# A change to a kernel

A Trainium2 kernel in raw Bass. Each change is traced through the code before it is run; then its result is given, and at the end why.

## The inputs

From the reference program:

~~~python
kernel_name = 'mk_early_fusion_embed_d1_tok_img1024_r4_794f15'
~~~

The reference program's inputs, by name, type and shape:

~~~text
x: float32 [16, 3, 96, 96]
x_txt: int32 [16, 32]
L0_tok_W: float32 [256, 768]
L0_tok_b: float32 [256]
L0_txt_weight_l: float32 [32000, 128]
L0_txt_weight_r: float32 [128, 256]
L0_attn_W_q: float32 [256, 1024]
L0_attn_W_k: float32 [256, 1024]
L0_attn_W_v: float32 [256, 1024]
L0_attn_W_gate: float32 [256, 1024]
L0_attn_b_gate: float32 [1024]
L0_attn_W_o: float32 [1024, 256]
L0_ffn_Wg: float32 [256, 8]
L0_ffn_W1: float32 [8, 256, 512]
L0_ffn_b1: float32 [8, 512]
L0_ffn_W2: float32 [8, 512, 256]
L0_ffn_b2: float32 [8, 256]
~~~

## The kernel

This version passes the check below. Parts that the changes do not touch are left out, as marked.

~~~python
from contextlib import ExitStack
import numpy as np
import concourse.bass as bass
from concourse import mybir
F32 = mybir.dt.float32
F32R = mybir.dt.float32r
I32 = mybir.dt.int32
U32 = mybir.dt.uint32
ALU = mybir.AluOpType
ACT = mybir.ActivationFunctionType
AX_X = mybir.AxisListType.X
P = 128
B, NP, NT = 16, 36, 32
T = NP + NT
TOK = B * T
D, PD = 256, 768
KE = 128
VOCAB = 32000
H, DK = 16, 64
HP = H // 2
E, FH = 8, 512
DC, PC, FC = D // P, PD // P, FH // P
HALF = TOK // 2
GB = 4
G = B // GB
GT = GB * T
# ... lines 27 to 34 left out
RT = -(-TOK // P)
DUP = RT * P - TOK
PICKS = 2
A = PICKS * RT
NB = (PICKS * TOK - E) // P + E
BN = -(-TOK // P)
XQ = -(-HALF // P)
XTAIL = HALF - (XQ - 1) * P
EARLY_W = 3
def build(nc, x_idx, patches, w_tok, b_tok, w_l, w_r, w_attn, w_o, w_gate, w_ffn, b_ffn, out, xrows):
    with ExitStack() as ctx:
# ... lines 46 to 48 left out
        def sb(name, shape, dt=F32, at=None):
            c = cursor if at is None else at
            t = nc.alloc_sbuf_tensor_at(name, shape, dt, offset=c[0])
            c[0] += -(-int(np.prod(shape[1:])) * 4 // 32) * 32
            assert c[0] <= nc.sbuf_usable_end
            return t
        hT = sb("hT", [P, DC, TOK])
# ... lines 56 to 58 left out
        oT = sb("oT", [P, HP, TOK])
        wo = sb("wo", [P, HP, D])
        end_o = cursor[0]
        causal = sb("causal", [P, 2, GT])
        causal_bits = sb("causal_bits", [P, 2, GT], U32)
        first = sb("first", [P, HALF])
        ident = sb("ident", [P, P])
        mean_w = sb("mean_w", [P, P])
        ones = sb("ones", [P, 1])
        eps = sb("eps", [P, 1])
        warm = sb("warm", [P, 1])
        btok = sb("btok", [P, DC])
        u_ok = sb("u_ok", [P, B])
        ok_col = sb("ok_col", [P, 1])
        ok_sum = sb("ok_sum", [1, 1], I32)
        wg = sb("wg", [P, DC, E])
# ... lines 75 to 81 stand in the diff
        row_no = sb("row_no", [P, PICKS, RT])
        ones_e = sb("ones_e", [P, E])
        spare_no = sb("spare_no", [P, 1])
        lgT = sb("lgT", [E, TOK])
        lg = sb("lg", [P, RT, E])
        pr = sb("pr", [P, RT, E])
        top = sb("top", [P, RT, 8])
        topi = sb("topi", [P, RT, 8], U32)
        topf = sb("topf", [P, RT, 8])
        rs = sb("rs", [P, 3, RT])
        idx_i = sb("idx_i", [P, G], I32)
# ... lines 93 to 107 left out
        kU = [sb(f"kU{i}", [P, TOK]) for i in range(2)]
        ln_end = cursor[0]
        qA = [sb(f"qA{i}", [P, TOK]) for i in range(2)]
        vb = [sb(f"vb{i}", [P, B, P]) for i in range(2)]
        pb = [sb(f"pb{i}", [P, 2, GT]) for i in range(2)]
# ... lines 113 to 118 left out
        over = [start_w]
        w1 = sb("w1", [P, E, 2 * WF], at=over)
        assert EARLY_W * 2 * WF * 4 <= start - start_w
        bias = sb("bias", [P, E, FH + D], at=over)
        xrow = sb("xrow", [P, 2, XQ, D], at=over)
        hrow = sb("hrow", [P, 2, XQ, D], at=over)
        cursor[0] = max(cursor[0], over[0])
        over = [start_o]
        share = sb("share", [P, PICKS, RT], at=over)
        share_hi = sb("share_hi", [P, PICKS, RT], F32R, at=over)
        share_lo = sb("share_lo", [P, PICKS, RT], F32R, at=over)
# ... lines 130 to 136 stand in the diff
        pos_i = sb("pos_i", [P, A], I32, at=over)
        place_of = sb("place_of", [P, A], at=over)
        border = sb("border", [P, A], at=over)
        in_block = sb("in_block", [P, A, NB], at=over)
        at_place = sb("at_place", [P, A, P], F32R, at=over)
        entry = sb("entry", [P, A, 3, NB], F32R, at=over)
# ... lines 143 to 145 left out
        gather_u = sb("gather_u", [P, NB], U32, at=over)
        scatter_u = sb("scatter_u", [P, NB], U32, at=over)
# ... lines 148 to 158 left out
        xc = sb("xc", [P, 2, DC, HALF])
        std = sb("std", [P, 2, HALF])
        vT = nc.alloc_sbuf_tensor_at("vT", [P, TOK], F32, offset=at_xc)
        over = [start]
# ... lines 163 to 169 left out
        ps = ctx.enter_context(nc.psum_tensor("ps", [P, 8, 512], F32))
        def slot(k, n=GT):
            return ps[:, 2 * k:2 * k + 2, 0:n]
        def half(t, c, lead=()):
            return t[(slice(None),) + lead + (slice(c * HALF, (c + 1) * HALF),)].rearrange(
                "p (j n) -> p j n", j=2)
        def banks(t):
            return t.rearrange("p (j n) -> p j n", j=2)
        def squares(c):
# ... lines 179 to 184 stand in the diff
        s_const = sem("s_const")
        s_gt_mm, s_gt = sem("s_gt_mm"), sem("s_gt")
        s_patch_mm, s_text_mm, s_emb, s_txt = sem("s_patch_mm"), sem("s_text_mm"), sem("s_emb"), sem("s_txt")
        s_mean, s_xc, s_sq, s_var, s_std = sem("s_mean"), sem("s_xc"), sem("s_sq"), sem("s_var"), sem("s_std")
        s_rstd, s_xn, s_xnhi, s_xnlo = sem("s_rstd"), sem("s_xn"), sem("s_xnhi"), sem("s_xnlo")
# ... lines 190 to 193 left out
        s_vt, s_vmm, s_v, s_pmm, s_p, s_omm, s_o = (sem(n) for n in ("s_vt", "s_vmm", "s_v", "s_pmm", "s_p", "s_omm", "s_o"))
        s_okcol, s_okmm, s_ok, s_way = sem("s_okcol"), sem("s_okmm"), sem("s_ok"), sem("s_way")
        s_womm, s_h2 = sem("s_womm"), sem("s_h2")
        s_rows_mm, s_rows, s_xrows, s_hrows = sem("s_rows_mm"), sem("s_rows"), sem("s_xrows"), sem("s_hrows")
        s_lgmm, s_lgt, s_lgtok, s_prob, s_exps = (sem(n) for n in ("s_lgmm", "s_lgt", "s_lgtok", "s_prob", "s_exps"))
        s_pick, s_count, s_share, s_off, s_place, s_entry, s_tabmm, s_owner, s_tab = (
            sem(n) for n in ("s_pick", "s_count", "s_share", "s_off", "s_place", "s_entry", "s_tabmm", "s_owner", "s_tab"))
# ... lines 201 to 208 left out
        def early(n, count):
            return isinstance(n, int) and n < count
# ... lines 211 to 215 left out
        def _(sp):
# ... lines 217 to 225 left out
            for hp in range(HP):
# ... lines 227 to 229 left out
                if hp == 1:
                    sp.dma_start(wo[:], w_o).then_inc(s_wo, 16)
                    sp.dma_start(wg[:], w_gate).then_inc(s_wg, 16)
# ... lines 233 to 236 left out
            with sp.If(in_range < P):
                with sp.Fori(0, HP) as hp:
# ... lines 239 to 242 left out
            sp.wait_ge(s_o, 4 * HP)
            sp.dma_start(w1[:, EARLY_W:], w_ffn[EARLY_W:].rearrange("e p n -> p e n")).then_inc(s_experts, 16)
            sp.dma_start(bias[:], b_ffn.to_broadcast([P, E * (FH + D)])).then_inc(s_bias, 16)
            def rows(dram, t, c, done):
                at = c * HALF
# ... lines 248 to 255 stand in the diff
            sp.wait_ge(s_xrows, 64)
            sp.wait_ge(s_hrows, 80)
            sp.wait_ge(s_added, 16 * NB)
        def three(pe, outs, pairs):
            for n, dst in enumerate(outs):
                for i, (shi, slo, mhi, mlo) in enumerate(pairs):
# ... lines 262 to 266 left out
        def _(pe):
# ... lines 268 to 277 left out
            def embed_text(c):
                if c == 0:
                    pe.wait_ge(s_const, 5)
                    pe.wait_ge(s_gath, 16 * G)
                    for g in range(G):
                        last = pe.transpose(ps[:, 7, g * P:(g + 1) * P], gath[:, g, :], ident[:])
                    last.then_inc(s_gt_mm, 1)
                    pe.wait_ge(s_gt, 1)
                    pe.wait_ge(s_wr, 32)
                for m in range(DC):
# ... lines 288 to 306 stand in the diff
                                         start=(m == 0), stop=(m == DC - 1))
                last.then_inc(s_var, 1)
            def project(hp, par, mat, c):
                k = proj_slot(hp, mat, c)
                pairs = [(whi[par][:, mat, m, :], wlo[par][:, mat, m, :],
                          [half(xnhi, c, (m,))[:, j, :] for j in range(2)],
                          [half(xnlo, c, (m,))[:, j, :] for j in range(2)]) for m in range(DC)]
                three(pe, [ps[:, 2 * k + j, 0:GT] for j in range(2)], pairs).then_inc(s_proj, 1)
            def first_projections():
# ... lines 316 to 320 left out
                pe.wait_ge(s_std, 2)
# ... lines 322 to 326 left out
            def projections(hp, par):
                pe.wait_ge(s_wlo, hp + 1)
                pe.wait_ge(s_qraw, 2 * hp)
                pe.wait_ge(s_vt, 2 * hp)
# ... lines 331 to 349 left out
            def turn_values(hp, g):
                pe.wait_ge(s_vt, 2 * hp + 1 + g // 2)
                if not (early(hp, 1) and g == 0):
                    pe.wait_ge(s_v, 4 * hp + g)
                for b in range(GB):
# ... lines 355 to 369 stand in the diff
                pe.wait_ge(s_p, 4 * a + g + 1)
                pe.wait_ge(s_v, 4 * a + g + 1)
                if not (early(a, 1) and g == 0):
                    pe.wait_ge(s_o, 4 * a + g)
                for b in range(GB):
                    for h in range(2):
                        last = pe.matmul(ps[DK * h:DK * (h + 1), 7, b * T:(b + 1) * T],
                                         vb[par][0:T, GB * g + b, DK * h:DK * (h + 1)],
                                         pb[g % 2][0:T, h, b * T:(b + 1) * T], start=True, stop=True)
                last.then_inc(s_omm, 1)
            def pair_step(hp, par):
                projections(hp, par)
                for g in range(G):
                    turn_values(hp, g)
                    if g + 1 < G:
                        pair_scores(hp - 1, 1 - par, g + 1)
                    mix(hp - 1, 1 - par, g)
            embed_patches(0)
# ... lines 388 to 397 stand in the diff
            pair_step(1, 1)
            with pe.Fori(2, HP, 2) as i:
                pair_step(i, 0)
                pair_step(i + 1, 1)
# ... lines 402 to 409 stand in the diff
                    pe.wait_ge(s_gdone, hp + 1)
                    for mat in range(MATS):
                        pe.wait_ge(s_gread, 4 * hp + mat + 1)
                        for c in range(2):
                            for j in range(2):
                                for m in range(DC):
                                    w = wraw[0][:, (mat * DC + m) * P:(mat * DC + m + 1) * P]
                                    last = pe.matmul(ps[:, 2 * c + j, 0:GT], w, half(gx, c, (m,))[:, j, :],
                                                     start=(m == 0), stop=(m == DC - 1))
                        last.then_inc(s_gproj, 1)
                    with pe.Fori(0, T) as d:
                        pe.wait_ge(s_gterm, T * hp + d + 1)
                        for c in range(2):
                            for j in range(2):
                                last = pe.matmul(ps[:, 2 * c + j, 0:GT], head_sum[:], half(gprod, c)[:, j, :],
                                                 start=True, stop=True)
                        last.then_inc(s_gbc, 1)
            pe.wait_ge(s_ok, 1)
# ... lines 428 to 452 stand in the diff
                    for m in range(DC):
                        t0 = (0 if src is xc else c * HALF) + q * P
                        cols = src[:, c, m, t0:t0 + w] if src is xc else src[:, m, t0:t0 + w]
# ... lines 456 to 472 stand in the diff
                if not early(b, 2):
                    pe.wait_ge(s_xt, b - 1)
                for m in range(DC):
                    last = pe.transpose(ps[:, 7 * par, m * P:(m + 1) * P], xg[par][:, m * P:(m + 1) * P], ident[:])
# ... lines 477 to 498 left out
            def down(b, par):
                e = expert_of(b)
                pe.wait_ge(s_hr, b + 1)
                if not early(b, 2):
# ... lines 503 to 507 left out
                last.then_inc(s_dn, 1)
            def block_step(b, par):
                up(b + 1, 1 - par)
# ... lines 511 to 536 stand in the diff
                    pe.wait_ge(s_entry, a // RT + 1)
                last = pe.matmul(ps[:, 6, 0:3 * NB], at_place[:, a, :], entry[:, a].rearrange("p v b -> p (v b)"),
                                 start=(a == 0), stop=(a == A - 1))
# ... lines 540 to 545 stand in the diff
            up(1, 1)
            turn_x(2, 0)
            turn_h(0, 0)
# ... lines 549 to 561 left out
        def _(act):
            def embed_patches(c):
                act.wait_ge(s_patch_mm, c + 1)
                for m in range(DC):
                    last = act.activation(
                        hT[:, m, c * HALF:(c + 1) * HALF].rearrange("p (b t) -> p b t", t=T)[:, :, 0:NP],
# ... lines 568 to 581 stand in the diff
            def split_pair(hp, par, wload):
                act.wait_ge(s_wload[par], wload)
                if not early(hp, 2):
                    act.wait_ge(s_proj, 2 * MATS * (hp - 1))
                act.activation(whi[par][:].rearrange("p a b n -> p (a b n)"), wraw[par][:, 0:WA], ACT.Copy)
                act.activation(bneg[par][:], wraw[par][:, WA:WA + 1], ACT.Copy, scale=-1.0).then_inc(s_whi, 1)
            def evacuate_gate(hp, par, c):
# ... lines 589 to 591 left out
                if not early(hp, 1):
# ... lines 593 to 598 left out
                act.activation(u_g[:, tok].rearrange("p (b t) -> p b t", t=T)[:, :, 1:T],
                               e_g[:, tok].rearrange("p (b t) -> p b t", t=T)[:, :, 1:T],
                               ACT.Copy, bias=1.0).then_inc(s_u, 1)
            def evacuate_q(hp, c):
# ... lines 603 to 605 left out
                act.activation(half(qraw, c), slot(proj_slot(hp, QUERY, c)), ACT.Copy).then_inc(s_qraw, 1)
            def evacuate_vt(hp, c):
# ... lines 608 to 610 left out
                act.activation(half(vT, c), slot(proj_slot(hp, VALUE, c)), ACT.Copy).then_inc(s_vt, 1)
            def evacuate_v(hp, par, g):
# ... lines 613 to 615 left out
                act.activation(vb[par][0:T, GB * g:GB * (g + 1), :].rearrange("p b n -> p (b n)"), ps[0:T, 6, :], ACT.Copy).then_inc(s_v, 1)
            def evacuate_o(a, g):
                act.wait_ge(s_omm, 4 * a + g + 1)
                act.activation(oT[:, bass.ds(a, 1), g * GT:(g + 1) * GT], ps[:, 7:8, 0:GT], ACT.Copy).then_inc(s_o, 1)
            def pair_step(hp, par, wload, tail=False):
# ... lines 621 to 633 left out
                for g in range(G):
                    evacuate_v(hp, par, g)
                    evacuate_o(hp - 1, g)
            act.wait_ge(s_const, 4)
            load_table(ACT.Sqrt)
            act.wait_ge(s_wr, 32)
# ... lines 640 to 653 stand in the diff
            split_pair(1, 1, 16)
            evacuate_q(0, 1)
            evacuate_vt(0, 1)
            evacuate_v(0, 0, 0)
            pair_step(1, 1, 32)
            with act.Fori(2, HP - 2, 2) as i:
                pair_step(i, 0, 8 * i + 16)
                pair_step(i + 1, 1, 8 * i + 32)
            pair_step(HP - 2, 0, 16 * (HP // 2))
            pair_step(HP - 1, 1, 0, tail=True)
            for g in range(G):
                evacuate_o(HP - 1, g)
            def general():
                with act.Fori(0, HP) as hp:
                    act.wait_ge(s_gw, 16 * hp + 16)
                    act.wait_ge(s_gdone, hp + 1)
                    act.activation(bneg[0][:], wraw[0][:, WA:WA + 1], ACT.Copy, scale=-1.0).then_inc(s_gset, 1)
# ... lines 671 to 679 left out
            def rows(n, t, c, banks3, tail):
                act.wait_ge(s_rows_mm, n + 1)
                act.activation(t[:, c, 0:4].rearrange("p (a q) d -> p a (q d)", a=2),
                               ps[:, banks3:banks3 + 2, :], ACT.Copy)
                act.activation(t[0:XTAIL, c, 4], ps[0:XTAIL, tail, 0:D], ACT.Copy).then_inc(s_rows, 1)
            def relu(b, par):
                act.wait_ge(s_th, b + 1)
                if not early(b, 2):
                    act.wait_ge(s_dn, b - 1)
                act.activation(hr[par][:], ps[:, 3 + par, :], ACT.Relu).then_inc(s_hr, 1)
            def scale(b, par):
                act.wait_ge(s_yb, b + 1)
                if not early(b, 2):
                    act.wait_ge(s_added, 16 * b - 16)
# ... lines 694 to 714 stand in the diff
            relu(0, 0)
            relu(1, 1)
            scale(0, 0)
# ... lines 718 to 728 left out
        def _(dve):
            links = [0]
            def link(ins):
                links[0] += 1
                ins.then_inc(s_link, 1)
                dve.wait_ge(s_link, links[0])
            dve.wait_ge(s_idx_in, 16)
            link(dve.tensor_copy(idx_f[:], idx_i[:]))
            link(dve.tensor_scalar(idx_n[:], idx_f[:], 0.0, float(VOCAB), ALU.is_lt, ALU.mult))
            link(dve.tensor_tensor(idx_f[:], idx_f[:], idx_n[:], ALU.add))
            dve.tensor_scalar(idx_u[:], idx_f[:], 0.0, float(VOCAB - 1), ALU.max, ALU.min).then_inc(s_idx, 1)
# ... lines 740 to 742 left out
            def embed_text(c):
                dve.wait_ge(s_text_mm, c + 1)
                for m in range(DC):
                    last = dve.tensor_copy(
# ... lines 747 to 773 stand in the diff
            def decay(hp, par):
                for c in range(2):
                    dve.wait_ge(s_u, 2 * hp + c + 1)
                    if not early(hp, 1):
                        dve.wait_ge(s_a, 4 * hp - 2 + 2 * c)
                    dve.tensor_tensor_scan(U[:, c * HALF:(c + 1) * HALF], u_g[:, c * HALF:(c + 1) * HALF], first[:],
                                           1.0, ALU.mult, ALU.add).then_inc(s_scan, 1)
                    dve.wait_ge(s_scan, 2 * hp + c + 1)
                    dve.wait_ge(s_proj, proj_done(hp, KEY, c))
                    if c == 0 and not early(hp, 2):
                        dve.wait_ge(s_pmm, 4 * hp - 4)
                    dve.tensor_tensor(half(kU[par], c), slot(proj_slot(hp, KEY, c)), half(U, c), ALU.mult).then_inc(s_ku, 1)
                dve.wait_ge(s_uok, hp + 1)
                dve.scalar_tensor_tensor(u_ok[:], U[:].rearrange("p (b t) -> p b t", t=T)[:, :, T - 1], U_LIMIT,
                                         u_ok[:], ALU.is_le, ALU.mult).then_inc(s_uok, 1)
            def invert(hp, g):
# ... lines 790 to 800 stand in the diff
                mask(hp - 1, 0)
                for g in range(3):
                    invert(hp, g)
                mask(hp - 1, 1)
                invert(hp, 3)
                mask(hp - 1, 2)
# ... lines 807 to 818 stand in the diff
            decay(0, 0)
            for g in range(G):
                invert(0, g)
            pair_step(1, 1)
            with dve.Fori(2, HP, 2) as i:
                pair_step(i, 0)
                pair_step(i + 1, 1)
            dve.wait_ge(s_uok, HP + 1)
            dve.tensor_reduce(ok_col[:], u_ok[:], AX_X, ALU.min).then_inc(s_okcol, 1)
# ... lines 828 to 834 stand in the diff
                dve.wait_ge(s_qa, 2 * HP)
                dve.tensor_tensor(gx[:], xnhi[:].bitcast(F32), xnlo[:].bitcast(F32), ALU.add)
# ... lines 837 to 841 left out
                def by_batch(t):
                    return t[:].rearrange("p (b t) -> p b t", t=T)
                with dve.Fori(0, HP) as hp:
# ... lines 845 to 854 left out
                    with dve.Fori(0, T, 2) as d:
                        for i in range(2):
                            dve.tensor_tensor(gprod[:], gq[:], gk[i][:], ALU.mult).then_inc(s_gterm, 1)
# ... lines 858 to 862 left out
                            dve.wait_ge(s_gbc, T * hp + d + i + 1)
                            for c in range(2):
                                dve.tensor_tensor(half(gprod, c), slot(c), half(gv[i], c), ALU.mult)
                            dve.drain()
                            dve.tensor_tensor(gsum[:], gsum[:], gprod[:], ALU.add)
                            dve.drain()
                    dve.tensor_copy(oT[:, bass.ds(hp, 1), :], gsum[:].unsqueeze(1))
                    dve.drain().then_inc(s_gdone, 1)
            in_range = dve.value_load(ok_sum[0:1, 0:1], min_val=0, max_val=P)
# ... lines 872 to 891 stand in the diff
            dve.tensor_tensor(lg[:], logits, wide(rs[:, 0, :]), ALU.subtract).then_inc(s_prob, 1)
            dve.wait_ge(s_exps, 1)
            link(dve.tensor_reduce(rs[:, 1, :], pr[:], AX_X, ALU.add))
            link(dve.reciprocal(rs[:, 1, :], rs[:, 1, :]))
            link(dve.tensor_tensor(pr[:], pr[:], wide(rs[:, 1, :]), ALU.mult))
            for r in range(RT):
                last = dve.max(top[:, r, :], pr[:, r, :])
            link(last)
            for r in range(RT):
                last = dve.max_index(topi[:, r, :], top[:, r, :], pr[:, r, :])
            link(last)
# ... lines 903 to 911 stand in the diff
                                   rs[:, 2, :].unsqueeze(1).to_broadcast([P, PICKS, RT]), ALU.mult))
            dve.memset(share[0:DUP, :, RT - 1], 0.0).then_inc(s_share, 1)
            dve.wait_ge(s_share, 2)
            dve.tensor_tensor(share_lo[:], share[:], share_hi[:].bitcast(F32), ALU.subtract).then_inc(s_share, 1)
            flat = "p e a -> p (e a)"
            dve.wait_ge(s_count, 1)
            link(dve.tensor_scalar(total[:], ps[:, 5, 0:A * E].rearrange("p (a e) -> p e a", e=E), float(D), None,
# ... lines 919 to 934 stand in the diff
            link(dve.tensor_scalar(pos_i[:], pos_i[:], P - 1, None, ALU.bitwise_and))
            link(dve.tensor_copy(place_of[:], pos_i[:]))
            link(dve.tensor_tensor(border[:], pos[:], place_of[:], ALU.subtract))
            dve.tensor_tensor(in_block[:], block_start[:].unsqueeze(1).to_broadcast([P, A, NB]),
                              border[:].unsqueeze(2).to_broadcast([P, A, NB]), ALU.is_equal).then_inc(s_off, 1)
            for i in range(PICKS):
                a = slice(i * RT, (i + 1) * RT)
                dve.tensor_tensor(at_place[:, a], place[:].unsqueeze(1).to_broadcast([P, RT, P]),
                                  place_of[:, a].unsqueeze(2).to_broadcast([P, RT, P]), ALU.is_equal
# ... lines 944 to 947 left out
            dve.tensor_scalar(owner_i[:], owner[:], -1.0, None, ALU.add).then_inc(s_owner, 1)
            dve.wait_ge(s_tabmm, 1)
            link(dve.tensor_copy(table[:], ps[:, 6, 0:3 * NB].rearrange("p (v b) -> p v b", b=NB)))
            dve.tensor_scalar(gather_u[:], table[:, 0, :], -1.0, 0.0, ALU.add, ALU.max).then_inc(s_tab, 1)
            link(dve.tensor_scalar(tab[:, 0, :], table[:, 0, :], 0.5, None, ALU.is_lt))
            link(dve.tensor_scalar(tab[:, 0, :], tab[:, 0, :], spare_no[:], -1.0, ALU.mult, ALU.add))
            dve.tensor_tensor(scatter_u[:], table[:, 0, :], tab[:, 0, :], ALU.add).then_inc(s_tab, 1)
            dve.tensor_tensor(shares[:], table[:, 1, :], table[:, 2, :], ALU.add).then_inc(s_tab, 1)
# ... lines 956 to 1001 left out
        def _(pool):
            pool.memset(ident[:], 0.0).then_inc(s_const, 1)
            pool.memset(mean_w[:], 1.0 / D).then_inc(s_const, 1)
            pool.memset(eps[:], LN_EPS).then_inc(s_const, 1)
# ... lines 1006 to 1019 left out
            pool.affine_select(out=keep, in_=keep, compare_op=ALU.is_ge, fill=0.0, base=0,
                               pattern=[[0, 2 * GB], [1, T]], channel_multiplier=-1).then_inc(s_const, 1)
# ... lines 1022 to 1026 left out
            def scale_q(hp, par):
                for c in range(2):
# ... lines 1029 to 1033 left out
                    pool.tensor_tensor(qA[par][:, tok], qraw[:, tok], invU[:, tok], ALU.mult).then_inc(s_qa, 1)
# ... lines 1035 to 1039 left out
            pool.memset(u_g[:].rearrange("p (b t) -> p b t", t=T)[:, :, 0:1], 0.0).then_inc(s_first, 1)
# ... lines 1041 to 1043 left out
            with pool.Fori(2, HP - 2, 2) as i:
                pair_step(i, 0)
                pair_step(i + 1, 1)
            pair_step(HP - 2, 0)
            pair_step(HP - 1, 1, tail=True)
            def iota(t, pattern, base, step=0):
# ... lines 1050 to 1056 stand in the diff
            iota(row_no[:, :, 0:RT - 1], [[0, PICKS], [P, RT - 1]], 1, 1)
            iota(row_no[:, :, RT - 1:RT], [[0, PICKS], [0, 1]], TOK - P + 1, 1)
            iota(spare_no[:], [[0, 1]], TOK + 1, 1)
            pool.memset(ones_e[:], 1.0)
            pool.memset(seg[:], 1.0)
# ... lines 1062 to 1068 stand in the diff
            pool.wait_ge(s_share, 3)
            pool.wait_ge(s_const, 7)
            for i in range(PICKS):
                a = slice(i * RT, (i + 1) * RT)
                for v, t in enumerate((row_no, share_hi, share_lo)):
                    t = t[:, i] if v == 0 else t[:, i].bitcast(F32)
                    last = pool.tensor_tensor(entry[:, a, v, :], in_block[:, a],
                                              t.unsqueeze(2).to_broadcast([P, RT, NB]), ALU.mult)
# ... lines 1077 to 1084 left out
            def scatter(b):
# ... lines 1086 to 1088 left out
                pool.indirect_dma_start(out=out,
                                        out_offset=bass.IndirectOffsetOnAxis(ap=scatter_u[:, b:b + 1], axis=0),
                                        in_=ys[b % 2][:], in_offset=None, bounds_check=TOK + P - 1,
                                        compute_op=ALU.add).then_inc(s_added, 16)
            pool.wait_ge(s_tab, 1)
            pool.wait_ge(s_xrows, 64)
# ... lines 1095 to 1097 left out
            pool.wait_ge(s_hrows, 80)
# ... lines 1099 to 1102 left out
def kernel(x, x_txt, L0_tok_W, L0_tok_b, L0_txt_weight_l, L0_txt_weight_r, L0_attn_W_q, L0_attn_W_k, L0_attn_W_v,
# ... lines 1104 to 1109 left out
    def rows(w, n):
        w = a(w)
        return w.reshape(n, P, w.shape[-1]).transpose(1, 0, 2)
# ... lines 1113 to 1130 left out
    ins = {n: nc.dram_tensor(n, v.shape, mybir.dt.from_np(v.dtype), kind="ExternalInput").ap()
           for n, v in arrays.items()}
    out = nc.dram_tensor("out", (TOK + P, D), F32, kind="ExternalOutput").ap()
    xrows = nc.dram_tensor("xrows", (TOK, D), F32, kind="Internal").ap()
# ... lines 1135 to 1137 left out
~~~

## The check

Each version is built for the chip and then run in the instruction-level simulator with its race detector on. The run must end, and the outputs must be finite and agree with the reference within bounds. A version can fail by a data race, a semaphore race, a deadlock, NaN or inf, wrong values, a read of memory that it has not written, or a refusal by the build. The simulator fills memory that was never written with NaN and refuses most reads of bytes that still belong to an earlier tile. The race detector takes semaphore waits and drains, with what follows from them, as order. Queue order serves between TensorE's matmuls and transposes, except in the row-tile case below; on another engine it does not order a compute instruction's write after an earlier compute instruction's read, whatever the distance. It also counts as data races, when nothing orders them, two engines on one PSUM bank and 32-partition quadrant, reads included; two matmuls from different row tiles of one tiling mode into one bank and quadrant; and two Pool instructions in which different Q7 cores both read or both write the same 16 partitions, the cores being counted from each operand's start partition. A wait on an engine's compute instruction covers its earlier compute instructions. Most reads of SBUF or PSUM bytes last written under another tensor's name are refused, padding included.

## Change 1, to the kernel above

~~~diff
--- before.py
+++ after.py
@@ -75,7 +75,7 @@
         tri = sb("tri", [P, P])
         expert_no = sb("expert_no", [P, PICKS, RT, E])
         seg = sb("seg", [P, E, A])
-        steps = sb("steps", [P, E, BN - 1])
+        steps = sb("steps", [P, E, BN])
         block_start = sb("block_start", [P, NB])
         block_no = sb("block_no", [P, NB, E])
         place = sb("place", [P, P])
@@ -130,7 +130,7 @@
         pick = sb("pick", [P, PICKS, RT, E], at=over)
         total = sb("total", [P, E, A], at=over)
         upto = sb("upto", [P, E, A], at=over)
-        more = sb("more", [P, E, BN - 1], at=over)
+        more = sb("more", [P, E, BN], at=over)
         blocks = sb("blocks", [P, 3, E], at=over)
         pos_e = sb("pos_e", [P, A, E], at=over)
         pos = sb("pos", [P, A], at=over)
@@ -179,6 +179,16 @@
             return oT[:, DC * c:DC * (c + 1), 0:HALF]
         def rstd(c):
             return oT[:, 2 * DC + c, 0:HALF]
+        def squares_of(g):
+            return oT[:, DC * (g % 2):DC * (g % 2 + 1), 0:GT]
+        def rstd_of(g):
+            return oT[:, 2 * DC + g % 2, 0:GT]
+        def centred(g):
+            return xc[:, g // 2, :, (g % 2) * GT:(g % 2 + 1) * GT]
+        def std_of(g):
+            return std[:, g // 2, (g % 2) * GT:(g % 2 + 1) * GT]
+        def group(t, g):
+            return t[:, :, g * GT:(g + 1) * GT]
         s_idx_in, s_idx, s_gath = sem("s_idx_in"), sem("s_idx"), sem("s_gath")
         s_emb_in = [sem(f"s_emb_in{i}") for i in range(EP + 1)]
         s_wr, s_wo, s_wg = sem("s_wr"), sem("s_wo"), sem("s_wg")
@@ -248,8 +258,8 @@
                 sp.dma_start(dram[at:at + (XQ - 1) * P].rearrange("(q p) d -> p q d", p=P), t[:, c, 0:XQ - 1]
                              ).then_inc(done, 16)
                 sp.dma_start(dram[at + (XQ - 1) * P:at + HALF], t[0:XTAIL, c, XQ - 1]).then_inc(done, 16)
-            for n, (dram, t, c, done) in enumerate(((xrows, xrow, 0, s_xrows), (out, hrow, 0, s_hrows),
-                                                    (out, hrow, 1, s_hrows), (xrows, xrow, 1, s_xrows))):
+            for n, (dram, t, c, done) in enumerate(((out, hrow, 0, s_hrows), (out, hrow, 1, s_hrows),
+                                                    (xrows, xrow, 0, s_xrows), (xrows, xrow, 1, s_xrows))):
                 sp.wait_ge(s_rows, n + 1)
                 rows(dram, t, c, done)
             sp.dma_start(out[TOK:TOK + P], hrow[:, 0, 0]).then_inc(s_hrows, 16)
@@ -288,19 +298,16 @@
                     last = pe.matmul(ps[:, 4 * c + 2 + m, 0:HB * NT], wr[:, m * P:(m + 1) * P],
                                      gT[:, c * HB * NT:(c + 1) * HB * NT], start=True, stop=True)
                 last.then_inc(s_text_mm, 1)
-            def mean(k, c):
-                if k == 0:
-                    pe.wait_ge(s_emb, c + 1)
-                    pe.wait_ge(s_txt, c + 1)
-                else:
-                    pe.wait_ge(s_h2, 2 * (c + 1))
+            def mean(c):
+                pe.wait_ge(s_emb, c + 1)
+                pe.wait_ge(s_txt, c + 1)
                 for j in range(2):
                     for m in range(DC):
                         last = pe.matmul(ps[:, 4 * c + j, 0:GT], mean_w[:], half(hT, c, (m,))[:, j, :],
                                          start=(m == 0), stop=(m == DC - 1))
                 last.then_inc(s_mean, 1)
-            def variance(k, c):
-                pe.wait_ge(s_sq, 2 * k + c + 1)
+            def variance(c):
+                pe.wait_ge(s_sq, c + 1)
                 for j in range(2):
                     for m in range(DC):
                         last = pe.matmul(ps[:, 4 * c + j, 0:GT], mean_w[:], banks(squares(c)[:, m, :])[:, j, :],
@@ -355,15 +362,15 @@
                     t = slice((GB * g + b) * T, (GB * g + b + 1) * T)
                     last = pe.transpose(ps[0:T, 6, b * P:(b + 1) * P], vT[:, t], ident[:])
                 last.then_inc(s_vmm, 1)
-            def pair_scores(a, par, g):
+            def pair_scores(a, par, g, bank=4):
                 pe.wait_ge(s_qa, 2 * a + 1 + g // 2)
                 if not (early(a, 1) and g == 0):
-                    pe.wait_ge(s_p, 4 * a + g)
+                    pe.wait_ge(s_p, 4 * a + g - (bank == 2 or (early(a, HP) and g > 1)))
                 for h in range(2):
                     rows = slice(DK * h, DK * (h + 1))
                     for b in range(GB):
                         t = slice((GB * g + b) * T, (GB * g + b + 1) * T)
-                        last = pe.matmul(ps[0:T, 4 + h, b * T:(b + 1) * T], kU[par][rows, t], qA[par][rows, t],
+                        last = pe.matmul(ps[0:T, bank + h, b * T:(b + 1) * T], kU[par][rows, t], qA[par][rows, t],
                                          start=True, stop=True)
                 last.then_inc(s_pmm, 1)
             def mix(a, par, g):
@@ -388,10 +395,10 @@
             embed_patches(1)
             embed_text(0)
             embed_text(1)
-            mean(0, 0)
-            mean(0, 1)
-            variance(0, 0)
-            variance(0, 1)
+            mean(0)
+            mean(1)
+            variance(0)
+            variance(1)
             first_projections()
             pe.wait_ge(s_qraw, 2)
             turn_values(0, 0)
@@ -402,8 +409,10 @@
             pe.wait_ge(s_okcol, 1)
             pe.matmul(ps[0:1, 0, 0:1], ok_col[:, 0:1], ones[:, 0:1], start=True, stop=True).then_inc(s_okmm, 1)
             for g in range(G):
-                pair_scores(HP - 1, 1, g)
-                mix(HP - 1, 1, g)
+                pair_scores(HP - 1, 1, g, bank=4 - 2 * (g % 2))
+                if g:
+                    mix(HP - 1, 1, g - 1)
+            mix(HP - 1, 1, G - 1)
             def general():
                 with pe.Fori(0, HP) as hp:
                     pe.wait_ge(s_gw, 16 * hp + 16)
@@ -428,25 +437,59 @@
             in_range = pe.value_load(ok_sum[0:1, 0:1], min_val=0, max_val=P)
             with pe.If(in_range < P):
                 general()
-            def out_projection(c, m, js=(0, 1)):
-                for j in js:
-                    for a in range(HP):
-                        last = pe.matmul(ps[:, 4 * c + 2 * m + j, 0:GT], wo[:, a, m * P:(m + 1) * P],
-                                         half(oT, c, (a,))[:, j, :], start=(a == 0), stop=(a == HP - 1))
-                if js[-1] == 1:
-                    last.then_inc(s_womm, 1)
+            def out_projection(g, m):
+                if g >= 2:
+                    pe.wait_ge(s_h2, 2 * (g - 2) + m + 1)
+                if m == 0 and g >= 1:
+                    pe.wait_ge(s_o, 4 * (HP - 1) + g + 1)
+                for a in range(HP):
+                    last = pe.matmul(ps[:, 2 * (g % 2) + m, 0:GT], wo[:, a, m * P:(m + 1) * P],
+                                     oT[:, a, g * GT:(g + 1) * GT], start=(a == 0), stop=(a == HP - 1))
+                last.then_inc(s_womm, 1)
+            def mean_of(g):
+                pe.wait_ge(s_h2, 2 * (g + 1))
+                if g >= 2:
+                    pe.wait_ge(s_std, 2 + g - 1)
+                for m in range(DC):
+                    last = pe.matmul(ps[:, 4 + g % 2, 0:GT], mean_w[:], group(hT, g)[:, m, :],
+                                     start=(m == 0), stop=(m == DC - 1))
+                last.then_inc(s_mean, 1)
+            def variance_of(g):
+                pe.wait_ge(s_sq, 2 + g + 1)
+                for m in range(DC):
+                    last = pe.matmul(ps[:, 4 + g % 2, 0:GT], mean_w[:], squares_of(g)[:, m, :],
+                                     start=(m == 0), stop=(m == DC - 1))
+                last.then_inc(s_var, 1)
+            def logits(g):
+                pe.wait_ge(s_xn, 2 + g + 1)
+                if g >= 2:
+                    pe.wait_ge(s_lgt, g - 1)
+                for m in range(DC):
+                    last = pe.matmul(ps[0:E, 6 + g % 2, 0:GT], wg[:, m, :], centred(g)[:, m, :],
+                                     start=(m == 0), stop=(m == DC - 1))
+                last.then_inc(s_lgmm, 1)
             pe.wait_ge(s_wo, 16)
-            pe.wait_ge(s_o, 4 * HP - 2)
+            pe.wait_ge(s_wg, 16)
+            pe.wait_ge(s_o, 4 * (HP - 1) + 1)
+            pe.wait_ge(s_p, 4 * HP)
             pe.wait_ge(s_way, 1)
             out_projection(0, 0)
             out_projection(0, 1)
-            pe.wait_ge(s_o, 4 * HP)
-            pe.wait_ge(s_p, 4 * HP)
-            out_projection(1, 0, (0,))
-            mean(1, 0)
-            out_projection(1, 0, (1,))
-            variance(1, 0)
+            out_projection(1, 0)
+            mean_of(0)
             out_projection(1, 1)
+            variance_of(0)
+            out_projection(2, 0)
+            mean_of(1)
+            out_projection(2, 1)
+            variance_of(1)
+            out_projection(3, 0)
+            mean_of(2)
+            logits(0)
+            out_projection(3, 1)
+            variance_of(2)
+            mean_of(3)
+            logits(1)
             def turn_rows(n, src, c, banks3):
                 for q in range(XQ):
                     w = P if q < XQ - 1 else XTAIL
@@ -456,17 +499,11 @@
                         o = (q % 2) * D + m * P
                         last = pe.transpose(ps[0:w, banks3[q // 2], o:o + P], cols, ident[:])
                 last.then_inc(s_rows_mm, 1)
-            def logits(c, bank):
-                for j in range(2):
-                    for m in range(DC):
-                        last = pe.matmul(ps[0:E, bank + j, 0:GT], wg[:, m, :], banks(xc[:, c, m, :])[:, j, :],
-                                         start=(m == 0), stop=(m == DC - 1))
-                last.then_inc(s_lgmm, 1)
             def turn_logits():
-                pe.wait_ge(s_lgt, 2)
+                pe.wait_ge(s_lgt, G)
                 for r in range(RT):
                     t0 = min(r * P, TOK - P)
-                    last = pe.transpose(ps[:, 2, r * E:(r + 1) * E], lgT[:, t0:t0 + P], ident[0:E, 0:E])
+                    last = pe.transpose(ps[:, 4, r * E:(r + 1) * E], lgT[:, t0:t0 + P], ident[0:E, 0:E])
                 last.then_inc(s_lgtok, 1)
             def turn_x(b, par):
                 pe.wait_ge(s_gx[par], 8 * b + 16 - 8 * par)
@@ -511,26 +548,27 @@
                 turn_x(b + 2, par)
                 turn_h(b, par)
                 down(b - 1, 1 - par)
-            pe.wait_ge(s_xn, 3)
-            pe.wait_ge(s_wg, 16)
-            logits(0, 0)
-            mean(1, 1)
-            turn_rows(0, xc, 0, (2, 3, 6))
-            variance(1, 1)
-            pe.wait_ge(s_lgt, 1)
-            turn_rows(1, hT, 0, (0, 1, 7))
+            pe.wait_ge(s_h2, 2 * G)
+            turn_rows(0, hT, 0, (0, 1, 2))
+            variance_of(3)
+            logits(2)
+            logits(3)
+            pe.wait_ge(s_std, 2 + G - 1)
+            turn_logits()
             pe.wait_ge(s_rows, 1)
-            turn_rows(2, hT, 1, (2, 3, 6))
-            pe.wait_ge(s_xn, 4)
-            logits(1, 4)
-            pe.wait_ge(s_rows, 3)
-            turn_logits()
-            turn_rows(3, xc, 1, (0, 1, 7))
+            turn_rows(1, hT, 1, (0, 1, 2))
+            pe.wait_ge(s_lgt, G)
+            turn_rows(2, xc, 0, (6, 7, 3))
+            pe.wait_ge(s_rows, 2)
+            turn_rows(3, xc, 1, (0, 1, 2))
             pe.wait_ge(s_const, 7)
             pe.wait_ge(s_pick, 1)
             picks = pick[:].rearrange("p i r e -> p (i r e)")
+            pe.wait_ge(s_prob, 1)
             pe.matmul(ps[:, 4, 0:A * E], tri[:], picks, start=True, stop=True)
+            pe.wait_ge(s_std, 2 + G)
             pe.matmul(ps[:, 5, 0:A * E], mean_w[:], picks, start=True, stop=True).then_inc(s_count, 1)
+            pe.wait_ge(s_rows, 3)
             for a in range(A):
                 if a % RT == 0:
                     pe.wait_ge(s_place, a // RT + 1)
@@ -540,6 +578,7 @@
             last.then_inc(s_tabmm, 1)
             pe.wait_ge(s_owner, 1)
             pe.wait_ge(s_experts, 16 * (EARLY_W + 1))
+            pe.wait_ge(s_rows, 4)
             turn_x(0, 0)
             turn_x(1, 1)
             up(0, 0)
@@ -568,14 +607,14 @@
                         ps[:, 4 * c + m, 0:HB * NP].rearrange("p (b t) -> p b t", t=NP),
                         ACT.Identity, bias=btok[:, m:m + 1])
                 last.then_inc(s_emb, 1)
-            def square(k, c):
-                act.wait_ge(s_xc, 2 * k + c + 1)
+            def square(c):
+                act.wait_ge(s_xc, c + 1)
                 act.activation(squares(c), xc[:, c], ACT.Square).then_inc(s_sq, 1)
-            def deviation(k, c):
-                act.wait_ge(s_var, 2 * k + c + 1)
+            def deviation(c):
+                act.wait_ge(s_var, c + 1)
                 act.activation(banks(std[:, c, :]), slot(2 * c), ACT.Sqrt, bias=eps[:]).then_inc(s_std, 1)
-            def split_stream(k, c):
-                act.wait_ge(s_xn, 2 * k + c + 1)
+            def split_stream(c):
+                act.wait_ge(s_xn, c + 1)
                 act.activation(xnhi[:, :, c * HALF:(c + 1) * HALF], xc[:, c], ACT.Copy).then_inc(s_xnhi, 1)
             def load_table(func):
                 act.activation(warm[:], eps[:], func)
@@ -640,14 +679,14 @@
             embed_patches(0)
             embed_patches(1)
             split_pair(0, 0, 16)
-            square(0, 0)
-            square(0, 1)
-            deviation(0, 0)
-            deviation(0, 1)
+            square(0)
+            square(1)
+            deviation(0)
+            deviation(1)
             load_table(ACT.Exp)
-            split_stream(0, 0)
+            split_stream(0)
             evacuate_gate(0, 0, 0)
-            split_stream(0, 1)
+            split_stream(1)
             evacuate_q(0, 0)
             evacuate_vt(0, 0)
             evacuate_gate(0, 0, 1)
@@ -694,21 +733,34 @@
                 col = shares[:, b:b + 1] if isinstance(b, int) else shares[:, bass.ds(b, 1)]
                 act.activation(ys[par][:], yb[par][:], ACT.Copy, scale=col).then_inc(s_ys, 1)
             load_table(ACT.Sqrt)
-            square(1, 0)
-            deviation(1, 0)
-            act.wait_ge(s_lgmm, 1)
-            act.activation(half(lgT, 0), ps[0:E, 0:2, 0:GT], ACT.Copy).then_inc(s_lgt, 1)
-            square(1, 1)
-            rows(0, xrow, 0, 2, 6)
-            deviation(1, 1)
+            def square_of(g):
+                act.wait_ge(s_xc, 2 + g + 1)
+                act.activation(squares_of(g), centred(g), ACT.Square).then_inc(s_sq, 1)
+            def deviation_of(g):
+                act.wait_ge(s_var, 2 + g + 1)
+                act.activation(std_of(g), ps[:, 4 + g % 2, 0:GT], ACT.Sqrt, bias=eps[:]).then_inc(s_std, 1)
+            def copy_logits(g):
+                act.wait_ge(s_lgmm, g + 1)
+                act.activation(lgT[:, g * GT:(g + 1) * GT], ps[0:E, 6 + g % 2, 0:GT], ACT.Copy).then_inc(s_lgt, 1)
+            square_of(0)
+            deviation_of(0)
+            square_of(1)
+            deviation_of(1)
+            square_of(2)
+            copy_logits(0)
+            deviation_of(2)
+            square_of(3)
+            copy_logits(1)
+            rows(0, hrow, 0, 0, 2)
+            deviation_of(3)
             load_table(ACT.Exp)
-            rows(1, hrow, 0, 0, 7)
-            rows(2, hrow, 1, 2, 6)
-            act.wait_ge(s_lgmm, 2)
-            act.activation(half(lgT, 1), ps[0:E, 4:6, 0:GT], ACT.Copy).then_inc(s_lgt, 1)
+            copy_logits(2)
+            copy_logits(3)
+            rows(1, hrow, 1, 0, 2)
             act.wait_ge(s_prob, 1)
             act.activation(pr[:], lg[:], ACT.Exp).then_inc(s_exps, 1)
-            rows(3, xrow, 1, 0, 7)
+            rows(2, xrow, 0, 6, 3)
+            rows(3, xrow, 1, 0, 2)
             act.wait_ge(s_share, 1)
             act.activation(share_hi[:], share[:], ACT.Copy).then_inc(s_share, 1)
             act.wait_ge(s_tab, 3)
@@ -747,27 +799,23 @@
                         hT[:, m, c * HALF:(c + 1) * HALF].rearrange("p (b t) -> p b t", t=T)[:, :, NP:T],
                         ps[:, 4 * c + 2 + m, 0:HB * NT].rearrange("p (b t) -> p b t", t=NT))
                 last.then_inc(s_txt, 1)
-            def centre(k, c):
-                dve.wait_ge(s_mean, 2 * k + c + 1)
-                if k == 0:
-                    dve.wait_ge(s_emb, c + 1)
-                    dve.wait_ge(s_txt, c + 1)
-                else:
-                    dve.wait_ge(s_h2, 2 * (c + 1))
+            def centre(c):
+                dve.wait_ge(s_mean, c + 1)
+                dve.wait_ge(s_emb, c + 1)
+                dve.wait_ge(s_txt, c + 1)
                 for m in range(DC):
                     last = dve.tensor_tensor(banks(xc[:, c, m, :]), half(hT, c, (m,)), slot(2 * c), ALU.subtract)
                 last.then_inc(s_xc, 1)
-            def normalise(k, c):
-                n = 2 * k + c
-                dve.wait_ge(s_std, n + 1)
+            def normalise(c):
+                dve.wait_ge(s_std, c + 1)
                 dve.reciprocal(rstd(c), std[:, c, :]).then_inc(s_rstd, 1)
-                dve.wait_ge(s_rstd, n + 1)
-                dve.wait_ge(s_sq, n + 1)
+                dve.wait_ge(s_rstd, c + 1)
+                dve.wait_ge(s_sq, c + 1)
                 for m in range(DC):
                     last = dve.tensor_tensor(xc[:, c, m, :], xc[:, c, m, :], rstd(c), ALU.mult)
                 last.then_inc(s_xn, 1)
-            def split_stream(k, c):
-                dve.wait_ge(s_xnhi, 2 * k + c + 1)
+            def split_stream(c):
+                dve.wait_ge(s_xnhi, c + 1)
                 tok = slice(c * HALF, (c + 1) * HALF)
                 dve.tensor_tensor(xnlo[:, :, tok], xc[:, c], xnhi[:, :, tok].bitcast(F32), ALU.subtract
                                   ).then_inc(s_xnlo, 1)
@@ -790,11 +838,11 @@
                 if not early(hp, 1):
                     dve.wait_ge(s_qa, 2 * hp - 1 + g // 2)
                 dve.reciprocal(invU[:, g * GT:(g + 1) * GT], U[:, g * GT:(g + 1) * GT]).then_inc(s_a, 1)
-            def mask(a, g):
+            def mask(a, g, bank=4):
                 dve.wait_ge(s_pmm, 4 * a + g + 1)
                 if not (early(a, 1) and g < 2):
                     dve.wait_ge(s_omm, 4 * a + g - 1)
-                dve.tensor_tensor(pb[g % 2][0:T].bitcast(U32), ps[0:T, 4:6, 0:GT].bitcast(U32), causal_bits[0:T],
+                dve.tensor_tensor(pb[g % 2][0:T].bitcast(U32), ps[0:T, bank:bank + 2, 0:GT].bitcast(U32), causal_bits[0:T],
                                   ALU.bitwise_and).then_inc(s_p, 1)
             def pair_step(hp, par):
                 decay(hp, par)
@@ -807,12 +855,12 @@
                 mask(hp - 1, 3)
             embed_text(0)
             embed_text(1)
-            centre(0, 0)
-            centre(0, 1)
-            normalise(0, 0)
-            split_stream(0, 0)
-            normalise(0, 1)
-            split_stream(0, 1)
+            centre(0)
+            centre(1)
+            normalise(0)
+            split_stream(0)
+            normalise(1)
+            split_stream(1)
             dve.wait_ge(s_const, 6)
             dve.tensor_scalar(causal_bits[:].bitcast(I32), causal[:], -1.0, None, ALU.mult)
             dve.wait_ge(s_first, 1)
@@ -828,7 +876,7 @@
             dve.wait_ge(s_okmm, 1)
             dve.tensor_copy(ok_sum[:], ps[0:1, 0, 0:1]).then_inc(s_ok, 1)
             for g in range(G):
-                mask(HP - 1, g)
+                mask(HP - 1, g, bank=4 - 2 * (g % 2))
             dve.wait_ge(s_ok, 1)
             def general():
                 dve.wait_ge(s_o, 4 * HP)
@@ -872,20 +920,42 @@
             with dve.If(in_range < P):
                 general()
             dve.drain().then_inc(s_way, 1)
-            def residual(c, m):
-                dve.wait_ge(s_womm, 2 * c + m + 1)
-                dve.tensor_tensor(half(hT, c, (m,)), half(hT, c, (m,)), slot(2 * c + m), ALU.add).then_inc(s_h2, 1)
+            def residual(g, m):
+                dve.wait_ge(s_womm, 2 * g + m + 1)
+                dve.tensor_tensor(group(hT, g)[:, m, :], group(hT, g)[:, m, :], ps[:, 2 * (g % 2) + m, 0:GT], ALU.add
+                                  ).then_inc(s_h2, 1)
+            def centre_of(g):
+                dve.wait_ge(s_mean, 2 + g + 1)
+                dve.wait_ge(s_h2, 2 * (g + 1))
+                dve.tensor_tensor(centred(g), group(hT, g),
+                                  ps[:, 4 + g % 2, 0:GT].unsqueeze(1).to_broadcast([P, DC, GT]), ALU.subtract
+                                  ).then_inc(s_xc, 1)
+            def normalise_of(g):
+                dve.wait_ge(s_std, 2 + g + 1)
+                dve.reciprocal(rstd_of(g), std_of(g)).then_inc(s_rstd, 1)
+                dve.wait_ge(s_rstd, 2 + g + 1)
+                dve.wait_ge(s_sq, 2 + g + 1)
+                dve.tensor_tensor(centred(g), centred(g), rstd_of(g).unsqueeze(1).to_broadcast([P, DC, GT]), ALU.mult
+                                  ).then_inc(s_xn, 1)
             residual(0, 0)
             residual(0, 1)
-            centre(1, 0)
             residual(1, 0)
-            normalise(1, 0)
+            centre_of(0)
             residual(1, 1)
-            centre(1, 1)
-            normalise(1, 1)
+            normalise_of(0)
+            residual(2, 0)
+            centre_of(1)
+            residual(2, 1)
+            normalise_of(1)
+            residual(3, 0)
+            centre_of(2)
+            residual(3, 1)
+            centre_of(3)
+            normalise_of(2)
+            normalise_of(3)
             def wide(t):
                 return t.unsqueeze(2).to_broadcast([P, RT, E])
-            logits = ps[:, 2, 0:RT * E].rearrange("p (r e) -> p r e", e=E)
+            logits = ps[:, 4, 0:RT * E].rearrange("p (r e) -> p r e", e=E)
             dve.wait_ge(s_const, 7)
             dve.wait_ge(s_lgtok, 1)
             link(dve.tensor_reduce(rs[:, 0, :], logits, AX_X, ALU.max))
@@ -903,9 +973,9 @@
             link(dve.tensor_copy(topf[:], topi[:]))
             def by_pick(t):
                 return t[:, :, 0:PICKS].rearrange("p r i -> p i r")
-            link(dve.tensor_tensor(pick[:], expert_no[:],
-                                   by_pick(topf).unsqueeze(3).to_broadcast([P, PICKS, RT, E]), ALU.is_equal))
-            dve.memset(pick[0:DUP, :, RT - 1, :], 0.0).then_inc(s_pick, 1)
+            dve.tensor_tensor(pick[:], expert_no[:],
+                              by_pick(topf).unsqueeze(3).to_broadcast([P, PICKS, RT, E]), ALU.is_equal
+                              ).then_inc(s_pick, 1)
             link(dve.tensor_tensor(rs[:, 2, :], top[:, :, 0], top[:, :, 1], ALU.add))
             link(dve.reciprocal(rs[:, 2, :], rs[:, 2, :]))
             link(dve.tensor_tensor(share[:], by_pick(top),
@@ -919,16 +989,16 @@
                                    ALU.mult))
             link(dve.tensor_tensor_scan(upto[:].rearrange(flat), seg[:].rearrange(flat), total[:].rearrange(flat),
                                         0.0, ALU.mult, ALU.add))
-            link(dve.tensor_tensor(more[:], upto[:, :, A - 1:A].to_broadcast([P, E, BN - 1]), steps[:], ALU.is_gt))
+            link(dve.tensor_tensor(more[:], upto[:, :, A - 1:A].to_broadcast([P, E, BN]), steps[:], ALU.is_gt))
             link(dve.tensor_reduce(blocks[:, 0, :], more[:], AX_X, ALU.add))
-            link(dve.tensor_scalar(blocks[:, 0, :], blocks[:, 0, :], 1.0, None, ALU.add))
             link(dve.tensor_tensor_scan(blocks[:, 1, :], ones_e[:], blocks[:, 0, :], 0.0, ALU.mult, ALU.add))
             link(dve.tensor_tensor(blocks[:, 1, :], blocks[:, 1, :], blocks[:, 0, :], ALU.subtract))
-            link(dve.tensor_scalar(blocks[:, 2, :], blocks[:, 1, :], float(P), None, ALU.mult))
             link(dve.tensor_tensor(upto[:], upto[:], total[:], ALU.subtract))
-            link(dve.tensor_tensor(upto[:], upto[:], blocks[:, 2, :].unsqueeze(2).to_broadcast([P, E, A]), ALU.add))
+            link(dve.scalar_tensor_tensor(upto[:], blocks[:, 1, :].unsqueeze(2).to_broadcast([P, E, A]), float(P),
+                                          upto[:], ALU.mult, ALU.add))
             link(dve.tensor_tensor(pos_e[:], ps[:, 4, 0:A * E].rearrange("p (a e) -> p a e", e=E),
                                    upto[:].rearrange("p e a -> p a e"), ALU.add))
+            dve.wait_ge(s_pick, 1)
             link(dve.tensor_tensor(pos_e[:], pos_e[:], pick[:].rearrange("p i r e -> p (i r) e"), ALU.mult))
             link(dve.tensor_reduce(pos[:], pos_e[:], AX_X, ALU.add))
             link(dve.tensor_copy(pos_i[:], pos[:]))
@@ -1050,7 +1120,7 @@
                 return pool.iota(t, pattern=pattern, base=base, channel_multiplier=step,
                                  allow_small_or_imprecise_dtypes=True)
             iota(expert_no[:], [[0, PICKS], [0, RT], [1, E]], 0)
-            iota(steps[:], [[0, E], [P, BN - 1]], P)
+            iota(steps[:], [[0, E], [P, BN]], 0)
             iota(block_start[:], [[P, NB]], 0)
             iota(block_no[:], [[1, NB], [0, E]], 0)
             iota(place[:], [[1, P]], 0)
@@ -1062,7 +1132,9 @@
             pool.memset(tri[:], 1.0).then_inc(s_link2, 1)
             pool.wait_ge(s_link2, 2)
             pool.memset(seg[:, :, 0:1], 0.0)
+            pool.memset(steps[:, :, 0:1], -1.0)
             pool.memset(row_no[0:DUP, :, RT - 1:RT], 0.0)
+            pool.memset(expert_no[0:DUP, :, RT - 1, :], -1.0)
             pool.affine_select(out=tri[:], in_=tri[:], compare_op=ALU.is_gt, fill=0.0, base=0,
                                pattern=[[1, P]], channel_multiplier=-1).then_inc(s_const, 1)
             pool.wait_ge(s_off, 1)
~~~

### Trace

1. Hunks in order.
 - `steps`, `more`: last dimension BN-1 becomes BN (8 to 9).
 - New helpers: `squares_of`, `rstd_of` (oT, columns 0:GT), `centred`, `std_of`, `group`.
 - SP row stores: hrow 0, hrow 1, xrow 0, xrow 1.
 - PE `mean`/`variance`/ACT `square`/DVE `centre` lose the index k.
 - `pair_scores`: new `bank` argument and a new `s_p` wait count; `mask`: `bank`.
 - Last head pair: banks alternate 4/5 and 2/3, mix is delayed one group.
 - `out_projection`, `mean_of`, `variance_of`, `logits` per group of 272 columns; banks 0-3, 4-5, 6-7; semaphores s_womm, s_h2, s_mean, s_var, s_lgmm.
 - Row turns and `turn_logits`: new banks; extra waits s_prob, s_std, s_rows.
 - ACT and DVE tails reordered to match.
 - DVE routing: pick without memset, s_pick on the compare, `scalar_tensor_tensor` for upto.
 - Pool: steps from 0 with -1 in column 0, expert_no -1 in duplicate rows.

2. Constants: T=68, TOK=1088, GT=272, G=4, HP=8, RT=9, DUP=64, A=18, BN=9.
 Does the block count survive? Steps are -1,128,...,1024. `more` counts one always, plus one per 128 exceeded, which equals the old eight comparisons plus 1.0. At 1088 tokens it gives 9. The memset of column 0 follows `pool.wait_ge(s_link2, 2)`, so the iota has finished; DVE reads after `dve.wait_ge(s_const, 7)`, met by the later affine_select. Growth is 32 bytes in each of two places.

3. Duplicate picks. Row 8 holds tokens 960..1087, and 960..1023 on partitions 0..63 repeat row 7. expert_no is -1 there, so the `is_equal` gives 0, as the removed memset did. `dve.wait_ge(s_pick, 1)` stands before DVE reads pick. The new upto line computes blocks*128 + upto, the same sum as the two removed lines.

4. `pair_scores`: the wait is `s_p, 4 * a + g - (bank == 2 or (early(a, HP) and g > 1))`. For the last pair a=7 the values are:
 - g=0, bank 4: 28, all earlier masks.
 - g=1, bank 2: 28.
 - g=2, bank 4: 29, so mask 0, which read banks 4-5, is done.
 - g=3, bank 2: 30, so mask 1, which read banks 2-3, is done.
 That matches `mask(HP - 1, g, bank=4 - 2 * (g % 2))`. Banks 2-3 are free of projections at g=1: PE has passed s_okcol, behind DVE's decays, and `pe.wait_ge(s_v, 4 * hp + g)` of pair 7, behind ACT's evacuations.

5. Who else meets the reduced count? `early(n, count)` returns `isinstance(n, int) and n < count`. With count HP=8 every Python integer a passes, not just 7. `pair_step(1, 1)` is called outside the Fori with hp=1, so it calls `pair_scores(hp - 1, 1 - par, g + 1)` with a=0 and the default bank=4. In the Fori, i is no Python integer, so the full count stays.
 For a=0:
 - group 1: g>1 is false, wait s_p>=1; mask 0 is done.
 - group 2: wait s_p>=2-1=1; only mask 0 is done, though group 1 sits in the same banks 4-5.
 - group 3: wait s_p>=3-1=2; only masks 0 and 1 are done, though group 2 sits in banks 4-5.
 In this pair the banks do not alternate: `mask(hp - 1, 1)` uses bank=4 and reads `ps[0:T, bank:bank + 2, 0:GT]`.

6. Does another wait order mask(0,1) before the scores of group 2? The PE order in `pair_step(1, 1)` is:
 - g=0: turn_values(1,0), pair_scores(0,1), mix(0,0).
 - g=1: turn_values(1,1), pair_scores(0,2), mix(0,1).
 Before pair_scores(0,2), mix(0,0) waited `s_p, 4 * a + g + 1` = 1. turn_values(1,1) waits s_vt >= 3 and s_v >= 5. s_v=5 is ACT's evacuate_v(1,0), which in ACT's order precedes evacuate_o(0,0) and so carries nothing about mask 1. The s_qa wait is 2*0+1+1 = 2, Pool's scaling for pair 0. mix(0,1), which does wait s_p>=2, comes only after pair_scores(0,2).
 So mask(0,1) on DVE, which waits s_pmm>=2 and reads banks 4-5, has no edge to the next matmuls into those banks.

7. Group 3 likewise: pair_scores(0,3) follows mix(0,1), with s_p>=2, and turn_values(1,2), with s_v>=6, meaning evacuate_v(1,1). Neither implies s_p=3, and mask(0,2) is still reading banks 4-5. The lines left out inside evacuate_v could add ACT waits, but what would have to be implied is a mask whose own consumer mix comes later on PE.
 DVE runs `mask(hp - 1, 1)` after three inverts, so it is hardly ahead of PE either. The Trainium skill's PSUM page says a TensorE write and a VectorE read of one bank and quadrant at once is a hardware collision, with no arbitration. The matmuls and the mask touch partitions 0..67 of the same two banks. This is an unordered write against a read.

8. Group pipeline: does squares_of collide with the projection's operand? out_projection(g) reads columns g*272 onward; squares and rstd use columns 0:272, read only by group 0. square_of(0) needs s_xc=3, after s_mean=3, after out_projection(0,1) on PE. square_of(2) overwrites the squares of group 0 behind mean_of(2), which follows variance_of(0) on PE.
 rstd_of(2) overwrites rstd_of(0), read by an earlier DVE multiply. Queue order would not serve, but s_std=5 descends from s_var, s_sq and s_xc=5, whose centre_of(2) follows normalise_of(0) on DVE. normalise_of(3) follows centre_of(3) likewise, behind normalise_of(1).

9. Banks in the tail. mean_of(2) waits s_std>=3, so deviation_of(0) has left bank 4. logits(1) in bank 7 follows out_projection(3,0), which waits s_o>=32. turn_logits in bank 4 waits s_std>=5; the tri matmul there waits s_prob, after DVE's last read of those logits; the mean_w matmul in bank 5 waits s_std>=6. turn_rows(1) waits s_rows>=1, turn_rows(2) s_lgt>=4, the table in bank 6 s_rows>=3.

10. Deadlock? PE reaches logits(0) before variance_of(2), and ACT has copy_logits(0) before deviation_of(2): same order. DVE's centre_of(3) needs mean_of(3), which needs s_std>=4, already behind. rows(0) on ACT needs only turn_rows(0), which waits s_h2>=8. No cycle appears.

11. Weighing. The tail looks ordered throughout. The one fault is in the first head pair: the shortened s_p count applies to a=0 with its fixed banks 4-5, leaving the scores of groups 2 and 3 unordered against the masks of groups 1 and 2. It holds on every schedule and comes early in the run, before any value is compared. The forecast is a data race on PSUM banks 4 and 5.

Verdict before the run: it fails with a data race (chance of passing: 4 in 100).

### Result

The version failed with a data race.

~~~text
PsumBankConflict: PSUM bank conflict (core 0): PE WRITE(ps) and the earlier DVE READ(ps) both use PSUM bank 4, partitions 0-31, and nothing orders them: the earlier instruction is DVE instruction #42 and engine PE is only synchronized with DVE instructions through #38.
Prior Instruction I-2832 : DVE TensorTensor wait:S[s_pmm]>=2 out=[dt.uint32@pb1_105_set:[[544, 68], [1, 544]]] in=[dt.uint32@ps_set+2048:[[4096, 68], [512, 2], [1, 272]], dt.uint32@causal_bits_55_set:[[544, 68], [1, 544]]] op=AluOpType.bitwise_and  update:S[s_p]++1
Current Instruction I-589 :  PE Matmult wait:S[s_p]>=1 out=[dt.float32@ps_set+2048:[[4096, 68], [1, 68]]] in=[dt.float32@qA0_100_set+544:[[1088, 64], [1, 68]], dt.float32@kU0_98_set+544:[[1088, 64], [1, 68]]] start_tensor_calc=True stop_tensor_calc=True tile_size=(64, 128) tile_position=(0, 0) 
~~~

## Trying a fix

Steps 5 and 6: PE I-589, released at `s_p` 1, overwrites bank 4 under DVE #42, mask(0,1), PE knowing only through #38. `early(a, HP)` set it off. The short count must apply only to pair HP-1, where banks alternate; this also restores group 3.

~~~diff
--- before.py
+++ after.py
@@ -366,5 +366,5 @@
                 pe.wait_ge(s_qa, 2 * a + 1 + g // 2)
                 if not (early(a, 1) and g == 0):
-                    pe.wait_ge(s_p, 4 * a + g - (bank == 2 or (early(a, HP) and g > 1)))
+                    pe.wait_ge(s_p, 4 * a + g - (bank == 2 or (early(a, HP) and not early(a, HP - 1) and g > 1)))
                 for h in range(2):
                     rows = slice(DK * h, DK * (h + 1))
~~~

For a=0 the waits return to 1, 2 and 3, so each mask has read banks 4 and 5 before the next scores. Pair 7 keeps 28, 28, 29 and 30, and its masks precede mixes in an order without a cycle. No space changes. The remaining risk is a second fault in the regrouped tail or in left-out lines that the early race hid; the printed waits there appear sufficient. Chance of passing: 84 in 100.

The patched version passed the check.

The pass confirms that the short count was the one fault the check had left to report; the last pair's own counts and the regrouped tail passed with it. The patched version was not run on a chip. The patch cures the fault: pair 0 gets its full count back, and pair HP - 1, where the banks alternate, keeps its earlier start. The first pair gives up only the unsafe overlap. No other printed call needs mending.

## Why change 1 failed

The deciding rule, in the check and on the Trainium skill's PSUM page, is that two engines must be ordered on one bank and quadrant. Before the change the full count `4 * a + g` gave that order, since each group's scores waited for the previous group's mask. A chip is exposed too: an overlap raises a collision and spoils data, and scores may be overwritten before masking (not run).

The trace in hindsight. Steps 5 and 6 decided it, and they hold: they computed the waits of the peeled call and found no other PE wait that implies the mask. Group 3 against mask(0,2), in step 7, is the same fault one group later; the run stopped before it, and the patched version waits for 3 there. Step 4's last-pair counts 28, 28, 29, 30 stay in the patched version. Its claim that banks 2-3 are free of projections rested in part on left-out lines (`proj_slot`, the evacuations), as did step 7 on `evacuate_v`. The pass agrees with steps 8 to 10 on the tail in the simulator; it settles nothing about a chip.

To carry over. When a wait is shortened because buffers now alternate, evaluate its condition for every call, including iterations peeled out of a loop with Python integers, and check that each call that gets the short count either alternates its buffers or has the order from another wait.
